# A change to a kernel

A Trainium2 kernel in Tile. Each change is traced through the code before it is run; then its result is given, and at the end why.

## The inputs

From the reference program:

~~~python
kernel_name = 'mk_seq_preln_d2_jaxref_r4_c1d18b'
~~~

The reference program's inputs, by name, type and shape:

~~~text
L0_attn_x: float32 [4, 1024, 256]
L0_attn_w_attn: float32 [256, 768]
L0_attn_b_attn: float32 [768]
L0_attn_w_proj: float32 [256, 256]
L0_attn_b_proj: float32 [256]
L0_ffn_router_w: float32 [256, 4]
L0_ffn_router_b: float32 [4]
L0_ffn_wq: float32 [4, 256, 256]
L0_ffn_bq: float32 [4, 256]
L0_ffn_wk: float32 [4, 256, 256]
L0_ffn_bk: float32 [4, 256]
L0_ffn_wv: float32 [4, 256, 256]
L0_ffn_bv: float32 [4, 256]
L0_ffn_wo: float32 [4, 256, 256]
L0_ffn_bo: float32 [4, 256]
L1_attn_Wq: float32 [256, 256]
L1_attn_Wk: float32 [256, 256]
L1_attn_Wv: float32 [256, 256]
L1_attn_Wo: float32 [256, 256]
L1_ffn_gate_w: float32 [256, 64]
L1_ffn_shared_gate_w: float32 [256, 1]
L1_ffn_shared_gate_up_w: float32 [256, 1024]
L1_ffn_shared_down_w: float32 [512, 256]
L1_ffn_expert_gate_up_w: float32 [64, 256, 256]
L1_ffn_expert_down_w: float32 [64, 128, 256]
~~~

## The kernel

This version passes the check below. Parts that the changes do not touch are left out, as marked.

~~~python
from contextlib import ExitStack
import numpy as np
import concourse.bass as bass
import concourse.tile as tile
from concourse import mybir
from concourse.masks import make_identity
from concourse._compat import with_exitstack
F32 = mybir.dt.float32
BF16 = mybir.dt.bfloat16
U32 = mybir.dt.uint32
I32 = mybir.dt.int32
AF = mybir.ActivationFunctionType
ALU = mybir.AluOpType
AX = mybir.AxisListType
PSUM = bass.MemoryType.PSUM
DRAM = bass.MemoryType.DRAM
P = 128
B, T, C = 4, 1024, 256
H, HD = 16, 16
VW = HD + 1
NG = 4
NT = T // P
NTOK = B * T
E0 = 4
E1, TOPK, CAP = 64, 8, 128
I1, IS = 128, 512
# ... lines 27 to 31 left out
XW = C + E1 + 1
NROW = NTOK + CAP
NSLOT = E1 * CAP
IN_ORDER = {getattr(mybir.EngineType, e) for e in ("PE", "DVE", "Activation")}
class Kernel:
    def __init__(self, ctx, tc, ins, out):
        self.tc, self.nc, self.ins, self.out = tc, tc.nc, ins, out
        nc = self.nc
        self.const = ctx.enter_context(tc.tile_pool(name="const", bufs=1))
        self.xpool = ctx.enter_context(tc.tile_pool(name="x", bufs=1))
        self.npool = ctx.enter_context(tc.tile_pool(name="xnT", bufs=2))
        self.small = ctx.enter_context(tc.tile_pool(name="small", bufs=2))
        self.sent = []
        self.x = []
        self.xnT_of = {}
        for b in range(B):
# ... lines 48 to 50 left out
            self.x.append(t)
        self.ident = self.const.tile([P, P], F32, tag="ident", name="ident")
        make_identity(nc, self.ident)
        self.z = self.const.tile([P, NTOK // P], F32, tag="z", name="z")
    def norm(self, b, ps, rows=None, pool=None):
        nc = self.nc
        x = self.x[b]
        mv = self.small.tile([P, NT, 2], F32, tag="mv", name="mv")
        for i in range(NT):
            st = self.small.tile([P, 6], F32, tag="st", name="st")
            nc.vector.bn_stats(st, x[:, i, :])
            nc.vector.bn_aggr(mv[:, i, :], st)
            if i == 3:
# ... lines 64 to 69 stand in the diff
        shift = self.small.tile([P, NT], F32, tag="shift", name="shift")
        nc.vector.scalar_tensor_tensor(shift, mv[:, :, 0], -1.0, rstd, ALU.mult, ALU.mult)
        xnT = (pool or self.npool).tile([P, 2, T], F32, tag="xnT", name="xnT")
        for h in range(2):
            if rows is None:
                part, here = self.new_rows(4), range(4)
            elif h == 0:
                part, here = rows, range(NT)
            else:
                here = ()
            for i in here:
                k = 4 * h + i
                nc.gpsimd.tensor_scalar(
                    part[:, i, 0:C], x[:, k, :], rstd[:, k : k + 1], shift[:, k : k + 1],
                    ALU.mult, ALU.add,
# ... lines 85 to 89 left out
            pt = ps.tile([P, 2, 4, P], F32, tag="s", name="pt")
            for q in range(4):
                for c in range(2):
                    nc.tensor.transpose(
                        pt[:, c, q, :], part[:, (4 * h if rows is not None else 0) + q, c * P : (c + 1) * P],
                        self.ident,
                    )
            nc.scalar.copy(
                xnT[:, :, h * 512 : (h + 1) * 512], pt.rearrange("p c q t -> p c (q t)")
            )
        self.xnT_of[b] = xnT
    def open_attention(self, ctx):
        tc, nc = self.tc, self.nc
        self.ps = ctx.enter_context(tc.tile_pool(name="ps", bufs=2, space=PSUM))
        self.ps_m = ctx.enter_context(tc.tile_pool(name="ps_m", bufs=3, space=PSUM))
        self.ps_av = ctx.enter_context(tc.tile_pool(name="ps_av", bufs=1, space=PSUM))
        self.qk = ctx.enter_context(tc.tile_pool(name="qk", bufs=3))
        self.pp = ctx.enter_context(tc.tile_pool(name="pp", bufs=6))
        self.p2 = ctx.enter_context(tc.tile_pool(name="p2", bufs=2))
        held = ctx.enter_context(tc.tile_pool(name="held", bufs=1))
        self.v_buf, self.mx_buf = [], []
        for k in range(2):
            v = held.tile([P, NT, H * VW + 32 - VW], F32, tag=f"v{k}", name=f"v{k}")
            nc.gpsimd.memset(v, 1.0)
            self.v_buf.append(v)
            m = held.tile([P, 4, 4, 32], F32, tag=f"mx{k}", name=f"mx{k}")
            nc.vector.memset(m, 0.0)
            self.mx_buf.append(m)
        self.n_v = self.n_mx = 0
        self.ident_b = held.tile([P, P], BF16, tag="ident_b", name="ident_b")
        nc.vector.tensor_copy(self.ident_b, self.ident)
        self.mask_kq = held.tile([P, P], BF16, tag="mask_kq", name="mask_kq")
        nc.gpsimd.memset(self.mask_kq, 0.0)
        nc.gpsimd.affine_select(
            self.mask_kq, self.mask_kq, pattern=[[1, P]], compare_op=ALU.is_ge, fill=NEG, base=0,
            channel_multiplier=-1,
        )
        self.mask = held.tile([P, P], F32, tag="mask", name="mask")
        nc.gpsimd.memset(self.mask, 0.0)
        nc.gpsimd.affine_select(
            self.mask, self.mask, pattern=[[-1, P]], compare_op=ALU.is_ge, fill=NEG, base=0,
            channel_multiplier=1,
# ... lines 132 to 135 left out
    def project(self, w, g, xnT, name, n=NT):
        nc = self.nc
        pt = self.ps.tile([P, 2, 512], F32, tag="s", name=name)
        for h in range((n + 3) // 4):
            wd = min(512, n * P - h * 512)
            for c in range(2):
                nc.tensor.matmul(
                    pt[:, h, 0:wd],
                    lhsT=w[:, c, g * P : (g + 1) * P],
                    rhs=xnT[:, c, h * 512 : h * 512 + wd],
# ... lines 146 to 149 left out
    def project_v(self, w, xnT, v, n=NT):
        nc = self.nc
        for h in range((n + 3) // 4):
            m = min(4, n - 4 * h)
            pt = self.ps.tile([P, 4, C], F32, tag="s", name="pv")
            for q in range(m):
                i = 4 * h + q
                for c in range(2):
                    nc.tensor.matmul(
                        pt[:, q, :],
                        lhsT=xnT[:, c, i * P : (i + 1) * P],
# ... lines 161 to 169 left out
    def out_bias(self, pool, tag, bv, bo, wo):
        nc = self.nc
        col = self.p2.tile([P, 2], F32, tag="bcol", name="bcol")
        nc.sync.dma_start(out=col, in_=bv.rearrange("o (c p) -> p (o c)", p=P))
        rep = self.p2.tile([P, 2, P], F32, tag="brep", name="brep", bufs=1)
        nc.vector.tensor_copy(rep, col.unsqueeze(2).to_broadcast([P, 2, P]))
        row = self.p2.tile([P, C], F32, tag="brow", name="brow", bufs=1)
        nc.sync.dma_start(out=row, in_=bo.to_broadcast([P, C]))
# ... lines 178 to 188 left out
    def units_of(self, job, causal):
# ... lines 190 to 193 left out
        for g in range(NG):
            for k, (at, w) in enumerate(halves):
                nq = w // P
                u = dict(job=job, g=g, k=k, q0=at, nq=nq, es={}, last=k == len(halves) - 1)
                parts = halves[: k + 1] if causal else halves
# ... lines 199 to 208 left out
    def max_width(self, u, step, causal):
        q, half, _ = step
# ... lines 211 to 225 left out
    def both(self, a, b, causal):
        nc = self.nc
        masks, after = [], []
# ... lines 229 to 286 left out
    def set_max(self, u):
# ... lines 288 to 301 left out
        part = u["qk"][0][:, u["q0"] : u["q0"] + nq * P]
# ... lines 303 to 349 left out
    def project_out(self, y, wo, give, n=NT):
        nc = self.nc
        yield
        for h in range((n + 3) // 4):
# ... lines 354 to 363 left out
            po = self.ps.tile([P, 4, C], F32, tag="s", name="po")
# ... lines 365 to 372 left out
    def add_to_x(self, b):
        def give(i, m, po):
            xs = self.x[b][:, i : i + m, :]
            self.nc.vector.tensor_tensor(xs, po, xs, ALU.add)
# ... lines 377 to 380 left out
    def _run_attention(self, jobs, causal):
        units = [u for job in jobs for u in self.units_of(job, causal)]
        ahead, behind, starts = [], [], {}
# ... lines 384 to 393 left out
        def begin(name, u, parts, now=False):
# ... lines 395 to 407 left out
        def divide(u):
            parts = self.divide(u)
# ... lines 410 to 428 left out
        held = []
        ended, divides, slow = [], [], []
        before = 0
# ... lines 432 to 444 left out
        for tick in range(len(ahead) + lead + 4):
# ... lines 446 to 462 left out
            if u is not None and not u["left"]:
                begin("set_max", u, self.set_max(u), True)
            while late and late[0][0] <= tick:
                _, u, kt, half = late.pop(0)
                if (u["g"], u["k"], kt, half) == (0, 0, u["kts"][0], 0):
                    settle(u["job"]["valued"])
                self.times_v(u, kt, half)
                if kt == u["kts"][-1] and half == 1:
# ... lines 471 to 473 left out
                    divides.append(u["divide"])
                    if u["g"] == NG - 1 and u["last"]:
                        begin("finish", u, finish(u))
                        ended.append(u["finish"])
            if b is not None and len(b[0]["es"][b[1][0]]) == 2:
                late += [(tick + 2 + h, b[0], b[1][0], h) for h in range(2)]
            for _ in range((len(running) + 3) // 4):
                parts = running.pop(0)
                if next(parts, self) is not self:
                    running.append(parts)
            if slow and next(slow[0], self) is self:
                slow.pop(0)
# ... lines 486 to 488 left out
        for parts in slow:
            settle(parts)
# ... lines 491 to 498 left out
    def layer0_attn(self):
        tc, nc, ins = self.tc, self.nc, self.ins
        wp, rp = self.w1, self.r1
        wq = self.load_w(wp, "wq", ins["a_wq"], 512)
        wk = self.load_w(wp, "wk", ins["a_wk"], 512)
        wv = self.load_w(wp, "wv", ins["a_wv"], C)
        wo = self.load_w(wp, "wo", ins["a_wo"], C)
# ... lines 506 to 509 left out
        nc.vector.tensor_scalar(bq, bq, 0.25, None, ALU.mult)
        bias = self.out_bias(rp, "a_bias", ins["a_bv"], ins["a_bo"], wo)
        kc = self.p2.tile([P, T], F32, tag="kc", name="kc")
# ... lines 513 to 515 left out
        for b in range(B):
            def prepare(job, b=b):
                yield from self.norm(b, self.ps, self.new_rows())
                job["xnT"] = self.xnT_of[b]
                self.add_bias(b, bias)
            def values(job):
                job["v"] = self.next_v()
                yield from self.project_v(wv, job["xnT"], job["v"])
            def make_qk(job, g):
                qa = self.qk.tile([P, T], F32, tag="qa", name="qa")
                ka = self.qk.tile([P, T], F32, tag="ka", name="ka")
                job["qk", g] = qa, ka
                pq = self.project(wq, g, job["xnT"], "pq")
# ... lines 529 to 532 left out
                pk = self.project(wk, g, job["xnT"], "pk")
                nc.vector.scalar_tensor_tensor(
                    ka, pk, bk[:, g : g + 1], kc, ALU.add, ALU.add
                )
                yield
            def finish(job, b=b):
                yield from self.project_out(job["y"], wo, self.add_to_x(b))
            jobs.append(dict(n=NT, prepare=prepare, make_qk=make_qk, values=values, finish=finish))
            jobs[b]["then"] = self.route0(b)
        self.run_attention(jobs, causal=True)
    def open_ffn(self, ctx):
        tc = self.tc
        self.r1 = ctx.enter_context(tc.tile_pool(name="r1", bufs=1))
        self.got = ctx.enter_context(tc.tile_pool(name="got", bufs=3))
        self.w1 = ctx.enter_context(tc.tile_pool(name="w1", bufs=2))
        dram = ctx.enter_context(tc.tile_pool(name="d1", bufs=1, space=DRAM))
        self.xc = [dram.tile([E0 * T, C], F32, tag=f"xc{b}", name=f"xc{b}") for b in range(B)]
# ... lines 550 to 552 left out
    def ffn_constants(self):
        nc, ins, rp, fp = self.nc, self.ins, self.r1, self.f1
# ... lines 555 to 557 left out
        nc.sync.dma_start(out=self.rb, in_=ins["r_b"].to_broadcast([P, E0]))
        self.tie = rp.tile([P, E0, E0], F32, tag="tie", name="tie")
        nc.gpsimd.memset(self.tie, 1.0)
        nc.gpsimd.affine_select(
            self.tie, self.tie, pattern=[[1, E0], [-1, E0]], compare_op=ALU.is_gt, fill=0.0, base=0,
            channel_multiplier=0,
        )
        self.f_bq = rp.tile([P, E0, NG], F32, tag="bq", name="bq")
        self.f_bk = rp.tile([P, E0, NG], F32, tag="bk", name="bk")
        nc.sync.dma_start(out=self.f_bq, in_=ins["f_bq"])
# ... lines 568 to 585 stand in the diff
        )
        self.base = rp.tile([P, E0], F32, tag="base", name="base")
        nc.gpsimd.iota(
            self.base, pattern=[[T, E0]], base=0, channel_multiplier=0,
            allow_small_or_imprecise_dtypes=True,
        )
        self.tiles = rp.tile([1, NT], F32, tag="tiles", name="tiles")
        nc.gpsimd.iota(
            self.tiles, pattern=[[P, NT]], base=0, channel_multiplier=0,
# ... lines 595 to 598 left out
    def route0(self, b):
        nc, rp, sm = self.nc, self.r1, self.small
        rows = self.new_rows()
        yield from self.norm(b, self.ps, rows)
        xnT = self.xnT_of[b]
# ... lines 604 to 607 left out
        for i in range(NT):
            for c in range(2):
                nc.tensor.matmul(
                    lg[:, i, :], lhsT=xnT[:, c, i * P : (i + 1) * P], rhs=self.rw[:, c, :],
# ... lines 612 to 614 left out
        nc.vector.tensor_tensor(pr, lg, self.rb.unsqueeze(1).to_broadcast([P, NT, E0]), ALU.add)
        yield from self.softmax(pr, pr, E0)
        square = [P, NT, E0, E0]
        of, other = pr.unsqueeze(3).to_broadcast(square), pr.unsqueeze(2).to_broadcast(square)
        gt = sm.tile(square, F32, tag="gt", name="gt")
        nc.vector.tensor_tensor(gt, other, of, ALU.is_gt)
        eq = sm.tile(square, F32, tag="eq", name="eq")
        nc.vector.tensor_tensor(eq, other, of, ALU.is_equal)
        nc.vector.tensor_tensor(eq, eq, self.tie.unsqueeze(1).to_broadcast(square), ALU.mult)
        nc.vector.tensor_tensor(gt, gt, eq, ALU.add)
        rank = sm.tile([P, NT, E0], F32, tag="rank", name="rank")
        nc.vector.tensor_reduce(rank, gt, AX.X, ALU.add)
# ... lines 627 to 630 left out
        for i in range(NT):
            nc.gpsimd.tensor_tensor(counts[:, i + 1, :], counts[:, i, :], mem[:, i, :], ALU.add)
# ... lines 633 to 651 left out
        nc.vector.tensor_tensor(
            more, cnt[0:1, :].unsqueeze(2).to_broadcast([1, E0, NT]),
            self.tiles.unsqueeze(1).to_broadcast([1, E0, NT]), ALU.is_gt,
        )
        nc.vector.tensor_reduce(self.n_of[:, b, :], more, AX.X, ALU.add)
        at = sm.tile([P, NT, E0], F32, tag="at", name="at")
        nc.vector.tensor_tensor(
            at, pc[:, 0:nb].rearrange("p (i e) -> p i e", e=E0),
            self.base.unsqueeze(1).to_broadcast([P, NT, E0]), ALU.add,
# ... lines 661 to 664 left out
        for k in range(2):
            for out, val in ((df, at), (wt, pr)):
                t = sm.tile([P, NT, E0], F32, tag="of_k", name="of_k")
                nc.vector.scalar_tensor_tensor(t, rank, float(k), val, ALU.is_equal, ALU.mult)
                nc.vector.tensor_reduce(out[:, :, k], t, AX.X, ALU.add)
# ... lines 670 to 672 left out
        for i in range(NT):
            for k in range(2):
                nc.vector.tensor_copy(dest[:, i, k : k + 1], df[:, i, k : k + 1])
                d = nc.gpsimd.indirect_dma_start(
                    out=self.xc[b][:, :],
                    out_offset=bass.IndirectOffsetOnAxis(ap=dest[:, i, k : k + 1], axis=0),
                    in_=rows[:, i, :], in_offset=None,
                )
                for o in sent:
                    self.tc.declare_no_dep(
                        d.ins, o.ins, reason="each token has its own places, and so its own rows"
                    )
                sent.append(d)
                yield
    def softmax(self, out, logits, n):
        nc = self.nc
# ... lines 689 to 694 stand in the diff
        nc.vector.reciprocal(m, m)
        nc.vector.tensor_tensor(out, out, m.unsqueeze(2).to_broadcast([P, NT, n]), ALU.mult)
    def layer0_ffn(self):
        tc, nc, ins = self.tc, self.nc, self.ins
        nf = self.small.tile([1, E0], F32, tag="nf", name="nmax")
        nc.vector.tensor_reduce(nf, self.n_of.rearrange("o b e -> o e b"), AX.X, ALU.max)
        n_tiles = self.r1.tile([1, E0], I32, tag="n", name="n")
        nc.vector.tensor_copy(n_tiles, nf)
        def load(e):
            wp = self.w1
            return dict(
                q=self.load_w(wp, "wq", ins["f_wq"][e], 512),
                k=self.load_w(wp, "wk", ins["f_wk"][e], 512),
                v=self.load_w(wp, "wv", ins["f_wv"][e], C),
                o=self.load_w(wp, "wo", ins["f_wo"][e], C),
            )
        w = load(0)
# ... lines 712 to 717 stand in the diff
            )
            for n in tc.Switch(count, NT + 1):
                jobs = [self.expert0(b, e, n, w, bias) for b in range(B)]
                if e == E0 - 1:
                    for b in range(B - 1):
                        jobs[b]["then"] = self.combine0(b)
                if n:
                    self.run_attention(jobs, causal=False)
                else:
                    for job in jobs:
                        for _ in job.get("then", ()):
                            pass
            w = following
    def expert0(self, b, e, n, w, bias):
        nc = self.nc
        cnt = self.routed[b]["cnt"]
        def prepare(job):
            rows = self.new_rows()
            nc.sync.dma_start(
                out=rows[:, 0:n],
                in_=self.xc[b][e * T : e * T + n * P, :].rearrange("(i p) c -> p i c", p=P),
            )
            kc = self.p2.tile([P, T], F32, tag="kc", name="kc")
            nc.gpsimd.iota(
                kc[:, 0 : n * P], pattern=[[1, n * P]], base=0, channel_multiplier=0,
# ... lines 743 to 745 left out
            nc.vector.tensor_scalar(
                kc[:, 0 : n * P], kc[:, 0 : n * P], cnt[:, e : e + 1], self.neg, ALU.is_ge, ALU.mult
# ... lines 748 to 750 left out
            xT = self.npool.tile([P, 2, T], F32, tag="xnT", name="xT")
            for h in range((n + 3) // 4):
                m = min(4, n - 4 * h)
                pt = self.ps.tile([P, 2, 4, P], F32, tag="s", name="pt")
# ... lines 755 to 764 left out
            job["xnT"] = xT
        def values(job):
            job["v"] = self.next_v()
            yield from self.project_v(w["v"], job["xnT"], job["v"], n)
        def make_qk(job, g):
            qa = self.qk.tile([P, T], F32, tag="qa", name="qa")
            ka = self.qk.tile([P, T], F32, tag="ka", name="ka")
            job["qk", g] = qa, ka
            pq = self.project(w["q"], g, job["xnT"], "pq", n)
# ... lines 774 to 777 left out
            pk = self.project(w["k"], g, job["xnT"], "pk", n)
            nc.vector.scalar_tensor_tensor(
                ka[:, 0 : n * P], pk, self.f_bk[:, e, g : g + 1], job["kc"][:, 0 : n * P],
                ALU.add, ALU.add
            )
            yield
        def give(i, m, po):
            os = self.pp.tile([P, 4, C], F32, tag="e", name="os")
            nc.vector.tensor_tensor(
                os[:, 0:m], po, bias.unsqueeze(1).to_broadcast([P, m, C]), ALU.add
            )
            r0 = e * T + i * P
            nc.gpsimd.dma_start(
                out=self.xc[b][r0 : r0 + m * P, :].rearrange("(i p) c -> p i c", p=P), in_=os[:, 0:m]
            )
        return dict(
            n=n, prepare=prepare, make_qk=make_qk, values=values,
            finish=lambda job: self.project_out(job["y"], w["o"], give, n),
        )
    def combine0(self, b):
# ... lines 798 to 801 left out
        def add():
            i, g = got.pop(0)
            xs = self.x[b][:, i, :]
            for k in range(2):
                nc.vector.scalar_tensor_tensor(
                    xs, g[:, k, :], r["wt"][:, i, k : k + 1], xs, ALU.mult, ALU.add
                )
        for i in range(NT):
            g = self.got.tile([P, 2, C], F32, tag="g", name="g")
            for k in range(2):
                at = self.small.tile([P, 1], U32, tag="at_k", name="at_k", bufs=4)
                nc.vector.tensor_copy(at, r["dest"][:, i, k : k + 1])
                nc.gpsimd.indirect_dma_start(
                    out=g[:, k, :], out_offset=None, in_=self.xc[b][:, :],
                    in_offset=bass.IndirectOffsetOnAxis(ap=at, axis=0),
                )
                yield
            got.append((i, g))
            if len(got) > 2:
                add()
        yield
        while got:
            add()
            yield
    def layer1_attn(self):
        tc, nc, ins = self.tc, self.nc, self.ins
        with tc.tile_pool(name="w2", bufs=1) as wp:
            self.rows = wp
# ... lines 830 to 835 left out
            cos = wp.tile([P, T], F32, tag="cos", name="cos")
            sin = wp.tile([P, T], F32, tag="sin", name="sin")
            one = wp.tile([P, 1], F32, tag="one", name="one")
# ... lines 839 to 842 left out
            for b in range(B):
                def prepare(job, b=b):
                    yield from self.norm(b, self.ps)
                    job["xnT"] = self.xnT_of[b]
                def values(job):
                    job["v"] = self.next_v()
                    yield from self.project_v(wv, job["xnT"], job["v"])
                def make_qk(job, g):
                    xnT = job["xnT"]
                    qa = self.qk.tile([P, T], F32, tag="qa", name="qa")
                    ka = self.qk.tile([P, T], F32, tag="ka", name="ka")
                    job["qk", g] = qa, ka
                    for a, w, ws in ((qa, wq, wqs), (ka, wk, wks)):
                        t = self.p2.tile([P, T], F32, tag="kc", name="rot")
                        pa = self.project(w, g, xnT, "pa")
                        if a is qa:
                            nc.vector.scalar_tensor_tensor(a, pa, 0.25, cos, ALU.mult, ALU.mult)
                        else:
                            nc.vector.scalar_tensor_tensor(a, pa, one, cos, ALU.add, ALU.mult)
                        yield
                        pb = self.project(ws, g, xnT, "pb")
                        nc.vector.scalar_tensor_tensor(
                            t, pb, 0.25 if a is qa else 1.0, sin, ALU.mult, ALU.mult
                        )
                        nc.gpsimd.tensor_tensor(a, a, t, ALU.add)
                        yield
                jobs.append(dict(
# ... lines 870 to 872 left out
                if b < B - 1:
                    jobs[b]["then"] = self.dispatch1(b)
            jobs[B - 1]["needs"] = self.combine0(B - 1)
            self.run_attention(jobs, causal=True)
    def open_moe(self, ctx):
        tc, nc, ins = self.tc, self.nc, self.ins
        wp = self.moe = ctx.enter_context(tc.tile_pool(name="m1", bufs=1))
        dram = ctx.enter_context(tc.tile_pool(name="dm", bufs=1, space=DRAM))
        self.xs = [
# ... lines 882 to 887 stand in the diff
            out=self.gw[:, :, 0:E1], in_=ins["g_w"].rearrange("(c p) e -> p c e", p=P)
        )
        nc.sync.dma_start(
            out=self.gw[:, :, E1 : E1 + 1], in_=ins["sg_w"].rearrange("(c p) e -> p c e", p=P)
        )
        self.before = wp.tile([P, P], F32, tag="before", name="before")
        nc.gpsimd.memset(self.before, 1.0)
        nc.gpsimd.affine_select(
            self.before, self.before, pattern=[[1, P]], compare_op=ALU.is_gt, fill=0.0, base=0,
            channel_multiplier=-1,
        )
        self.allones = wp.tile([P, P], F32, tag="allones", name="allones")
        nc.gpsimd.memset(self.allones, 1.0)
        self.first = wp.tile([P, E1], F32, tag="first", name="first")
        nc.gpsimd.iota(
            self.first, pattern=[[CAP, E1]], base=1, channel_multiplier=0,
            allow_small_or_imprecise_dtypes=True,
        )
        self.full = wp.tile([1, 1], I32, tag="full", name="full")
        self.counts = wp.tile([P, NT + 1, E1], F32, tag="counts", name="counts")
        nc.vector.memset(self.counts[:, NT, :], 0.0)
    def temporary(self, name):
# ... lines 910 to 931 stand in the diff
        yield
        yield from self.route1(b, rows, self.xnT_of[b], self.ps_m, self.temporary)
        if b == B - 2:
            self.sgu = self.xpool.tile([P, 2, 2 * IS], F32, tag="x0", name="sgu")
            nc.sync.dma_start(
                out=self.sgu, in_=self.ins["sgu_w"].rearrange("(c p) n -> p c n", p=P)
            )
            self.sdw = self.xpool.tile([P, IS // P, C], F32, tag="x1", name="sdw")
# ... lines 940 to 942 left out
            self.xn0 = self.xpool.tile([P, 2, T], F32, tag="x2", name="xn0")
            nc.sync.dma_start(out=self.xn0, in_=self.xn_d[0])
    def route1(self, b, rows, xnT, pm, temporary):
        nc, sm = self.nc, self.small
        nc.gpsimd.iota(
            rows[:, :, XW - 1], pattern=[[P, NT]], base=b * T, channel_multiplier=1,
# ... lines 949 to 951 left out
        for h in range(2):
            pl = pm.tile([P, 512], F32, tag="t", name="pl")
            lg = pl[:, 0 : 4 * (E1 + 1)].rearrange("p (i e) -> p i e", e=E1 + 1)
            for q in range(4):
                i = 4 * h + q
                for c in range(2):
                    nc.tensor.matmul(
                        lg[:, q, :], lhsT=xnT[:, c, i * P : (i + 1) * P], rhs=self.gw[:, c, :],
                        start=(c == 0), stop=(c == 1),
                    )
            nc.vector.tensor_copy(pr[:, 4 * h : 4 * h + 4, :], lg[:, :, 0:E1])
            nc.vector.tensor_copy(self.z[:, b * NT + 4 * h : b * NT + 4 * h + 4], lg[:, :, E1])
            yield
        yield
        m = sm.tile([P, NT], F32, tag="sm_m", name="sm_m")
# ... lines 967 to 972 stand in the diff
        nc.vector.tensor_reduce(m, pr, AX.X, ALU.add)
        nc.vector.reciprocal(m, m)
        nc.vector.tensor_tensor(pr, pr, m.unsqueeze(2).to_broadcast(wide), ALU.mult)
        yield
        mem = temporary("mem")
        v8 = sm.tile([P, NT, TOPK], F32, tag="v8", name="v8")
        for i in range(NT):
# ... lines 980 to 986 left out
        for i in range(NT):
            nc.gpsimd.tensor_tensor(counts[:, i + 1, :], counts[:, i, :], mem[:, i, :], ALU.add)
        total = sm.tile([P, NT], F32, tag="total", name="total")
        nc.vector.tensor_reduce(total, v8, AX.X, ALU.add)
        nc.vector.reciprocal(total, total)
        nc.vector.tensor_tensor(pr, pr, mem, ALU.mult)
        yield
        nc.vector.tensor_tensor(
            rows[:, :, C : C + E1], pr, total.unsqueeze(2).to_broadcast(wide), ALU.mult
# ... lines 996 to 1006 left out
        pce = pc.rearrange("p (i e) -> p i e", e=E1)
        nc.vector.scalar_tensor_tensor(mem, pce, float(CAP), mem, ALU.is_lt, ALU.mult)
        slot = temporary("slot")
        nc.vector.tensor_tensor(slot, pce, self.first.unsqueeze(1).to_broadcast(wide), ALU.add)
        nc.vector.tensor_tensor(slot, slot, mem, ALU.mult)
        yield
        last = b == B - 1
        none = sm.tile([P, NT, TOPK], F32, tag="none", name="none")
        nc.gpsimd.iota(
            none, pattern=[[P * TOPK, NT], [P, TOPK]],
            base=NSLOT + 1 + (0 if last else b * T * TOPK),
            channel_multiplier=1, allow_small_or_imprecise_dtypes=True,
        )
        s8 = sm.tile([P, NT, TOPK], F32, tag="s8", name="s8")
        for i in range(NT):
            nc.vector.max(s8[:, i, :], slot[:, i, :])
        lost = sm.tile([P, NT, TOPK], F32, tag="lost", name="lost")
        nc.vector.scalar_tensor_tensor(lost, s8, 0.5, none, ALU.is_lt, ALU.mult)
        nc.vector.tensor_tensor(lost, lost, s8, ALU.add)
        dest = sm.tile([P, NT, TOPK], U32, tag="dest", name="dest")
        yield
        if b == B - 2:
            pf = pm.tile([P, 512], F32, tag="t", name="pf")
            nc.tensor.matmul(
                pf[:, 0:E1], lhsT=self.allones, rhs=counts[:, NT, :], start=True, stop=True
            )
            least = sm.tile([P, 1], F32, tag="least", name="least")
            nc.vector.tensor_reduce(least, pf[:, 0:E1], AX.X, ALU.min)
            nc.vector.tensor_scalar(least, least, float(CAP), None, ALU.is_ge)
            nc.vector.tensor_copy(self.full, least[0:1, :])
        yield
        for i in range(NT):
            for k in range(TOPK):
                at = dest[:, i, k : k + 1]
                nc.vector.tensor_scalar(at, lost[:, i, k : k + 1], -1.0, None, ALU.add)
                d = nc.gpsimd.indirect_dma_start(
                    out=self.xs[int(last)][:, :],
                    out_offset=bass.IndirectOffsetOnAxis(ap=at, axis=0),
                    in_=rows[:, i, :], in_offset=None,
                )
                for o in self.sent:
                    self.tc.declare_no_dep(
                        d.ins, o.ins, reason="a slot is one token's; the rows behind are used once"
# ... lines 1050 to 1061 stand in the diff
                        pgu[:, k, :],
                        lhsT=self.sgu[:, c, k * IS + f * P : k * IS + (f + 1) * P],
                        rhs=xs[:, c, :],
# ... lines 1065 to 1076 stand in the diff
                    po[:, q, :], lhsT=act[:, f, q * P : (q + 1) * P],
                    rhs=self.sdw[:, f, :], start=(f == 0), stop=(f == IS // P - 1),
# ... lines 1079 to 1085 stand in the diff
        with ExitStack() as ctx:
# ... lines 1087 to 1136 stand in the diff
                yield
                pg = pm.tile([P, 512], F32, tag="t", name="pg")
                for i in range(NT):
                    for c in range(2):
                        nc.tensor.matmul(
                            pg[:, i : i + 1], lhsT=xnT[:, c, i * P : (i + 1) * P],
                            rhs=self.gw[:, c, E1 : E1 + 1], start=(c == 0), stop=(c == 1),
                        )
                nc.vector.tensor_copy(self.z[:, last * NT :], pg[:, 0:NT])
                yield
            def load_weights(e):
                gu = ep.tile([P, 2, 2 * I1], F32, tag="gu", name="gu")
                nc.sync.dma_start(out=gu, in_=ins["e_gu"][e].rearrange("(c p) f -> p c f", p=P))
                dn = ep.tile([P, C], F32, tag="dn", name="dn")
                nc.sync.dma_start(out=dn, in_=ins["e_dn"][e])
                weights[e] = gu, dn
            def load_tokens(e, xs):
# ... lines 1154 to 1160 stand in the diff
                for c in range(2):
                    nc.tensor.transpose(
                        pt[:, c * P : (c + 1) * P], xg[:, c * P : (c + 1) * P], self.ident
                    )
                xT = p4.tile([P, 2 * P], F32, tag="xT", name="xT")
                nc.scalar.copy(xT, pt[:, 0 : 2 * P])
                idx = p8.tile([P, 1], U32, tag="idx", name="idx")
                nc.vector.tensor_copy(idx, xg[:, XW - 1 : XW])
                yield
                ph = pm.tile([P, 512], F32, tag="t", name="ph")
                for c in range(2):
                    nc.tensor.matmul(
                        ph[:, 0 : 2 * I1], lhsT=xT[:, c * P : (c + 1) * P], rhs=gu[:, c, :],
                        start=(c == 0), stop=(c == 1),
                    )
                sl = p4.tile([P, I1], F32, tag="sle", name="sle")
                nc.scalar.activation(sl, ph[:, 0:I1], AF.Silu)
                ac = p4.tile([P, I1], F32, tag="ace", name="ace")
                nc.vector.tensor_tensor(ac, sl, ph[:, I1 : 2 * I1], ALU.mult)
                yield
                pa = pm.tile([P, 512], F32, tag="t", name="pa3")
                nc.tensor.transpose(pa[:, 0:P], ac, self.ident)
                aT = p4.tile([P, P], F32, tag="aT", name="aT")
                nc.scalar.copy(aT, pa[:, 0:P])
                yield
                po = pm.tile([P, 512], F32, tag="t", name="poe")
# ... lines 1187 to 1201 stand in the diff
                    load_weights(e)
                for step in range(E1 + 3):
                    if step + 3 < E1:
# ... lines 1205 to 1227 stand in the diff
            )
# ... lines 1229 to 1246 stand in the diff
    k = Kernel(ctx, tc, ins, out)
    k.open_moe(ctx)
    with ExitStack() as att:
        k.open_attention(att)
        k.open_ffn(att)
        with (
            tc.tile_pool(name="f1", bufs=1) as k.f1,
            tc.tile_pool(name="rows", bufs=2) as k.rows,
# ... lines 1255 to 1259 left out
def _strips(w):
    w = np.asarray(w)
    out = np.zeros((*w.shape[:-1], H, 32), w.dtype)
    out[..., :HD] = w.reshape(*w.shape[:-1], H, HD)
    return out.reshape(*w.shape[:-1], H * 32)
def _by_row(v, bias_row=None, max_row=0.0):
    v = v.reshape(H, 32).copy()
    if bias_row is not None:
        v[:, ROW_BIAS] = bias_row
    v[:, ROW_MAX] = max_row
    return np.ascontiguousarray(v.reshape(NG, P).T)
def _swapped(w):
    return w.reshape(w.shape[0], -1, 2)[:, :, ::-1].reshape(w.shape)
def _constants():
    row = np.arange(P) % 32
    pos = np.arange(T, dtype=np.float32)
    pos_rows = np.zeros((P, T), np.float32)
    pos_rows[row == ROW_BIAS] = pos
    pos_rows[row == ROW_MAX] = 1.0
    half = HD // 2
    inv = np.float32(10000.0) ** (-np.arange(0, half, dtype=np.float32) * np.float32(2.0) / np.float32(HD))
    ang = pos[None, :] * inv.astype(np.float32)[:, None]
    cos_rows = np.zeros((P, T), np.float32)
    sin_rows = np.zeros((P, T), np.float32)
# ... lines 1284 to 1292 left out
def _layout(i):
# ... lines 1294 to 1297 left out
    d = dict(
# ... lines 1299 to 1308 left out
        b_wq=_strips(n["L1_attn_Wq"].T), b_wqs=_strips(_swapped(n["L1_attn_Wq"].T)),
        b_wk=_strips(n["L1_attn_Wk"].T), b_wks=_strips(_swapped(n["L1_attn_Wk"].T)),
        b_wv=n["L1_attn_Wv"].T, b_wo=n["L1_attn_Wo"].T,
# ... lines 1312 to 1317 left out
def build(arrays):
    import concourse.bacc as bacc
    nc = bacc.Bacc("TRN2", target_bir_lowering=False, num_devices=1)
    ins = {
        k: nc.dram_tensor(f"in_{k}", a.shape, mybir.dt.from_np(a.dtype), kind="ExternalInput").ap()
        for k, a in arrays.items()
    }
    out = nc.dram_tensor("out_rows", (NROW, C), F32, kind="ExternalOutput").ap()
# ... lines 1326 to 1328 left out
def kernel(**inputs):
    from concourse.bass_utils import run_bass_kernel_spmd as _run
# ... lines 1331 to 1333 left out
    return r.results[0]["out_rows"][:NTOK].reshape(B, T, C)
~~~

## The check

Each version is built for the chip and then run in the instruction-level simulator with its race detector on. The run must end, and the outputs must be finite and agree with the reference within bounds. A version can fail by a data race, a semaphore race, a deadlock, NaN or inf, wrong values, a read of memory that it has not written, or a refusal by the build. The simulator fills memory that was never written with NaN and refuses most reads of bytes that still belong to an earlier tile. Tile gives a tile its slot at its first write; tiles of one tag take their slots in the order in which the code first writes them, while other ready work may be reordered; a deadlock over slots is found when the kernel is built.

## Change 1, to the kernel above

~~~diff
--- before.py
+++ after.py
@@ -64,6 +64,7 @@
                 yield
         rstd = self.small.tile([P, NT], F32, tag="rstd", name="rstd")
         nc.vector.tensor_scalar(rstd, mv[:, :, 1], EPS, None, ALU.add)
+        yield
         nc.scalar.activation(rstd, rstd, AF.Sqrt)
         yield
         nc.vector.reciprocal(rstd, rstd)
@@ -568,18 +569,14 @@
         nc.sync.dma_start(out=self.f_bk, in_=ins["f_bk"])
         nc.vector.tensor_scalar(self.f_bq, self.f_bq, 0.5, None, ALU.mult)
         self.n_of = rp.tile([1, B, E0], F32, tag="n_of", name="n_of")
-        empty = self.empty(fp)
+        empty = self.empty(fp, (B - 1) * T)
         zeros = empty[:, 0:C]
+        self.unfilled = empty
         for b in range(B):
             nc.sync.dma_start(
                 out=self.xc[b].rearrange("(i p) c -> p i c", p=P),
                 in_=zeros.unsqueeze(1).to_broadcast([P, E0 * NT, C]),
             )
-        nc.sync.dma_start(
-            out=self.xs[0][0:NSLOT, :].rearrange("(e p) c -> p e c", p=P),
-            in_=empty.unsqueeze(1).to_broadcast([P, E1, XW]),
-        )
-        nc.sync.dma_start(out=self.out[NTOK:NROW, :], in_=zeros)
         nc.gpsimd.affine_select(
             self.before, self.before, pattern=[[1, P]], compare_op=ALU.is_gt, fill=0.0, base=0,
             channel_multiplier=-1,
@@ -689,6 +686,7 @@
         m = self.small.tile([P, NT], F32, tag="sm_m", name="sm_m")
         nc.vector.tensor_reduce(m, logits, AX.X, ALU.max)
         nc.vector.tensor_tensor(out, logits, m.unsqueeze(2).to_broadcast([P, NT, n]), ALU.subtract)
+        yield
         nc.scalar.activation(out, out, AF.Exp)
         yield
         nc.vector.tensor_reduce(m, out, AX.X, ALU.add)
@@ -712,6 +710,18 @@
         for e in range(E0):
             bias = self.out_bias(self.f1, f"bias{e}", ins["f_bv"][e], ins["f_bo"][e], w["o"])
             following = load(e + 1) if e + 1 < E0 else None
+            if e == 0:
+                zeros = self.unfilled[:, 0:C]
+                nc.sync.dma_start(
+                    out=self.xs[0][0:NSLOT, :].rearrange("(e p) c -> p e c", p=P),
+                    in_=self.unfilled.unsqueeze(1).to_broadcast([P, E1, XW]),
+                )
+                nc.sync.dma_start(
+                    out=self.sums[1].rearrange("(i p) c -> p i c", p=P),
+                    in_=zeros.unsqueeze(1).to_broadcast([P, (B - 1) * NT + 1, C]),
+                )
+                nc.sync.dma_start(out=self.sums[0][(B - 1) * T :, :], in_=zeros)
+                nc.sync.dma_start(out=self.out[NTOK:NROW, :], in_=zeros)
             count = nc.values_load(
                 n_tiles[0:1, e : e + 1], min_val=0, max_val=NT,
                 skip_runtime_bounds_check_because="a sum of NT comparisons",
@@ -882,6 +892,9 @@
             dram.tile([NSLOT + n * T * TOPK, XW], F32, tag=f"xs{k}", name=f"xs{k}")
             for k, n in enumerate((B - 1, 1))
         ]
+        self.sums = [
+            dram.tile([(B - 1) * T + CAP, C], F32, tag=f"sum{k}", name=f"sum{k}") for k in range(2)
+        ]
         self.xn_d = [dram.tile([P, 2, T], F32, tag=f"xn{b}", name=f"xn{b}") for b in range(B - 1)]
         self.gw = wp.tile([P, 2, E1 + 1], F32, tag="gw", name="gw")
         nc.sync.dma_start(
@@ -910,22 +923,22 @@
         return self.got.tile([P, 2, C], F32, tag="g", name=name).rearrange(
             "p k c -> p (k c)"
         ).rearrange("p (i e) -> p i e", e=E1)
-    def empty(self, pool):
+    def empty(self, pool, spare):
         nc = self.nc
         empty = pool.tile([P, XW], F32, tag="empty", name="empty")
         nc.gpsimd.memset(empty, 0.0)
         nc.gpsimd.iota(
-            empty[:, XW - 1 : XW], pattern=[[0, 1]], base=NTOK, channel_multiplier=1,
+            empty[:, XW - 1 : XW], pattern=[[0, 1]], base=spare, channel_multiplier=1,
             allow_small_or_imprecise_dtypes=True,
         )
         return empty
-    def half(self, b, h):
+    def half(self, of, b, h):
         r0 = b * T + h * 512
-        return self.out[r0 : r0 + 512, :].rearrange("(q p) c -> p q c", p=P)
+        return of[r0 : r0 + 512, :].rearrange("(q p) c -> p q c", p=P)
     def dispatch1(self, b):
         nc = self.nc
         for h in range(2):
-            nc.sync.dma_start(out=self.half(b, h), in_=self.x[b][:, 4 * h : 4 * h + 4, :])
+            nc.sync.dma_start(out=self.half(self.sums[0], b, h), in_=self.x[b][:, 4 * h : 4 * h + 4, :])
         rows = self.rows.tile([P, NT, XW], F32, tag="rowsx", name="rowsx")
         yield from self.norm(b, self.ps, rows)
         nc.sync.dma_start(out=self.xn_d[b], in_=self.xnT_of[b])
@@ -967,6 +980,7 @@
         wide = [P, NT, E1]
         nc.vector.tensor_reduce(m, pr, AX.X, ALU.max)
         nc.vector.tensor_tensor(pr, pr, m.unsqueeze(2).to_broadcast(wide), ALU.subtract)
+        yield
         nc.scalar.activation(pr, pr, AF.Exp)
         yield
         yield
@@ -1050,12 +1064,11 @@
                     )
                 self.sent.append(d)
                 yield
-    def shared_half(self, b, h, xnT, os_pool, give):
-        nc, p2, ps = self.nc, self.p3, self.ps3
+    def shared_up(self, h, xnT, act):
+        nc = self.nc
         xs = xnT[:, :, h * 512 : (h + 1) * 512]
-        act = p2.tile([P, IS // P, 512], F32, tag="act", name="act")
         for f in range(IS // P):
-            pgu = ps.tile([P, 2, 512], F32, tag="s", name="pgu")
+            pgu = self.ps3.tile([P, 2, 512], F32, tag="s", name="pgu")
             for k in range(2):
                 for c in range(2):
                     nc.tensor.matmul(
@@ -1065,12 +1078,13 @@
                         start=(c == 0),
                         stop=(c == 1),
                     )
-            sl = p2.tile([P, 512], F32, tag="sl", name="sl")
+            sl = self.p3.tile([P, 512], F32, tag="sl", name="sl")
             nc.scalar.activation(sl, pgu[:, 0, :], AF.Silu)
             nc.vector.tensor_tensor(act[:, f, :], sl, pgu[:, 1, :], ALU.mult)
             yield
-        po = ps.tile([P, 4, C], F32, tag="s", name="po3")
-        os = p2.tile([P, 4, C], F32, tag="os", name="os")
+    def shared_down(self, b, h, act, sig, to, add):
+        nc = self.nc
+        po = self.ps3.tile([P, 4, C], F32, tag="s", name="po3")
         for q in range(4):
             for f in range(IS // P):
                 nc.tensor.matmul(
@@ -1079,7 +1093,12 @@
                 )
             if q == 1:
                 yield
-        give(b, h, po, os)
+        for q in range(4):
+            k = b * NT + 4 * h + q
+            nc.vector.scalar_tensor_tensor(
+                to[:, q, :], po[:, q, :], sig[:, k : k + 1], add[:, q, :], ALU.mult, ALU.add
+            )
+        nc.sync.dma_start(out=self.half(self.out, b, h), in_=to)
         yield
     def layer1_ffn(self):
         tc, nc, ins, out = self.tc, self.nc, self.ins, self.out
@@ -1087,50 +1106,47 @@
             ps = self.ps3 = ctx.enter_context(tc.tile_pool(name="ps3", bufs=2, space=PSUM))
             pm = ctx.enter_context(tc.tile_pool(name="ps3m", bufs=4, space=PSUM))
             wp = ctx.enter_context(tc.tile_pool(name="w3", bufs=1))
-            ep = ctx.enter_context(tc.tile_pool(name="e3", bufs=6))
-            p2 = self.p3 = ctx.enter_context(tc.tile_pool(name="p3", bufs=2))
+            ep = ctx.enter_context(tc.tile_pool(name="e3", bufs=4))
+            p2 = ctx.enter_context(tc.tile_pool(name="p3", bufs=4))
+            self.p3 = ctx.enter_context(tc.tile_pool(name="p3s", bufs=2))
             p4 = ctx.enter_context(tc.tile_pool(name="p4", bufs=4))
-            p8 = ctx.enter_context(tc.tile_pool(name="p8", bufs=8))
+            p8 = ctx.enter_context(tc.tile_pool(name="p8", bufs=6))
             xp = ctx.enter_context(tc.tile_pool(name="xnT3", bufs=2))
             rows = wp.tile([P, NT, XW], F32, tag="rowsx", name="rowsx")
             sig = wp.tile([P, NTOK // P], F32, tag="sig", name="sig")
             last = B - 1
-            adds, stores = [], []
-            def apart(a, others):
-                for o in others:
-                    tc.declare_no_dep(a.ins, o.ins, reason="no slot holds a token of this batch")
-            def gated(b, h, po, os):
-                for q in range(4):
-                    k = b * NT + 4 * h + q
-                    nc.vector.scalar_tensor_tensor(
-                        os[:, q, :], po[:, q, :], sig[:, k : k + 1], self.x[b][:, 4 * h + q, :],
-                        ALU.mult, ALU.add,
-                    )
-                d = nc.sync.dma_start(out=self.half(b, h), in_=os)
-                apart(d, adds)
-                stores.append(d)
-            def added(b, h, po, os):
-                k = b * NT + 4 * h
-                nc.vector.tensor_tensor(
-                    os, po, sig[:, k : k + 4].unsqueeze(2).to_broadcast([P, 4, C]), ALU.mult
-                )
-                nc.gpsimd.dma_start(out=self.half(b, h), in_=os, accum_op=ALU.add)
+            acts = ctx.enter_context(tc.tile_pool(name="acts", bufs=2 * (B - 1)))
+            held = []
+            def sum_tile():
+                return p2.tile([P, 4, C], F32, tag="sum", name="sum")
             def shared():
                 k = last * NT
                 nc.scalar.activation(sig[:, 0:k], self.z[:, 0:k], AF.Sigmoid)
+                xnT = self.xn0
                 for b in range(B):
-                    if b == 0:
-                        xnT = self.xn0
-                    elif b < last:
-                        xnT = ahead.pop(0)
-                    else:
-                        xnT = self.xnT_of[b]
+                    if b == last:
                         nc.scalar.activation(sig[:, k : k + NT], self.z[:, k : k + NT], AF.Sigmoid)
+                        for h in range(2):
+                            act = wp.tile([P, IS // P, 512], F32, tag="act", name="act")
+                            yield from self.shared_up(h, self.xnT_of[b], act)
+                            x = self.x[b][:, 4 * h : 4 * h + 4, :]
+                            yield from self.shared_down(b, h, act, sig, sum_tile(), x)
+                        continue
                     if b + 1 < last:
-                        ahead.append(xp.tile([P, 2, T], F32, tag="xnT", name="xnT"))
-                        nc.sync.dma_start(out=ahead[-1], in_=self.xn_d[b + 1])
+                        after = xp.tile([P, 2, T], F32, tag="xnT", name="xnT")
+                        nc.sync.dma_start(out=after, in_=self.xn_d[b + 1])
                     for h in range(2):
-                        yield from self.shared_half(b, h, xnT, p2, gated if b == last else added)
+                        act = acts.tile([P, IS // P, 512], F32, tag="act", name="act")
+                        yield from self.shared_up(h, xnT, act)
+                        held.append((b, h, act))
+                    xnT = after
+            def together():
+                for b, h, act in held:
+                    parts = [sum_tile() for _ in self.sums]
+                    for part, of in zip(parts, self.sums):
+                        nc.sync.dma_start(out=part, in_=self.half(of, b, h))
+                    nc.gpsimd.tensor_tensor(parts[0], parts[0], parts[1], ALU.add)
+                    yield from self.shared_down(b, h, act, sig, parts[1], parts[0])
             def norm_last():
                 yield from self.norm(last, ps, rows)
                 xnT = self.xnT_of[last]
@@ -1154,7 +1170,7 @@
                 xg = ep.tile([P, XW], F32, tag="xg", name="xg")
                 nc.sync.dma_start(out=xg, in_=xs[e * CAP : (e + 1) * CAP, :])
                 tokens[e] = xg
-            def expert(e):
+            def expert(e, to):
                 gu, dn = weights.pop(e)
                 xg = tokens.pop(e)
                 pt = pm.tile([P, 512], F32, tag="t", name="pt3")
@@ -1187,15 +1203,13 @@
                 nc.tensor.matmul(po[:, 0:C], lhsT=aT, rhs=dn, start=True, stop=True)
                 ye = p8.tile([P, C], F32, tag="ye", name="ye")
                 nc.vector.tensor_scalar(ye, po[:, 0:C], xg[:, C + e : C + e + 1], None, ALU.mult)
-                d = nc.gpsimd.indirect_dma_start(
-                    out=out[:, :], out_offset=bass.IndirectOffsetOnAxis(ap=idx[:, 0:1], axis=0),
+                of = to[e % len(to)]
+                nc.gpsimd.indirect_dma_start(
+                    out=of[:, :], out_offset=bass.IndirectOffsetOnAxis(ap=idx[:, 0:1], axis=0),
                     in_=ye, in_offset=None, compute_op=ALU.add,
                 )
-                if adds is not None:
-                    apart(d, stores)
-                    adds.append(d)
-                yield
-            def experts(xs):
+                yield
+            def experts(xs, to):
                 live = []
                 for e in range(3):
                     load_tokens(e, xs)
@@ -1205,23 +1219,25 @@
                         load_tokens(step + 3, xs)
                         load_weights(step + 3)
                     if step < E1:
-                        live.append(expert(step))
+                        live.append(expert(step, to))
                     for parts in live:
                         next(parts)
                     if step >= 3:
                         live.pop(0)
                     yield
-            weights, tokens, ahead = {}, {}, []
+            weights, tokens = {}, {}
             with tc.manual_schedule(engines={mybir.EngineType.PE}):
-                rest, normed, steps = shared(), norm_last(), experts(self.xs[0])
+                rest, normed, steps = shared(), norm_last(), experts(self.xs[0], self.sums)
                 for k in range(4):
                     next(rest)
                 for k, _ in enumerate(steps):
-                    if k % 4 < 3:
+                    if k % 2 == 0:
                         next(rest, None)
                     next(normed, None)
                 for _ in rest:
                     pass
+                for _ in together():
+                    pass
             flag = nc.values_load(
                 self.full[0:1, 0:1], min_val=0, max_val=1,
                 skip_runtime_bounds_check_because="a comparison's result",
@@ -1229,18 +1245,17 @@
             for full in tc.Switch(flag, 2):
                 if full:
                     continue
-                adds = None
                 with tc.manual_schedule(engines={mybir.EngineType.PE}):
                     nc.sync.dma_start(
                         out=self.xs[1][0:NSLOT, :].rearrange("(e p) c -> p e c", p=P),
-                        in_=self.empty(wp).unsqueeze(1).to_broadcast([P, E1, XW]),
+                        in_=self.empty(wp, NTOK).unsqueeze(1).to_broadcast([P, E1, XW]),
                     )
                     def temporary(name):
-                        return p2.tile([P, NT, E1], F32, tag=name, name=name)
+                        return wp.tile([P, NT, E1], F32, tag=name, name=name)
                     self.sent = []
                     for _ in self.route1(last, rows, self.xnT_of[last], pm, temporary):
                         pass
-                    for _ in experts(self.xs[1]):
+                    for _ in experts(self.xs[1], [out]):
                         pass
 @with_exitstack
 def tile_kernel(ctx, tc, ins, out):
~~~

### Trace

1. The hunks, in order.
- `norm`: a `yield` between the Vector add into `rstd` and the `Sqrt`.
- `ffn_constants`: `empty(fp, (B - 1) * T)`, kept as `self.unfilled`; the fills of `xs[0]` and the tail of `out` leave.
- `softmax`: a `yield` before `Exp`.
- `layer0_ffn`: at e == 0, fills of `xs[0]`, `sums[1]`, the tail of `sums[0]`, the tail of `out`.
- `open_moe`: two DRAM tiles `sums`, [3200, 256].
- `empty` and `half` get a parameter; `dispatch1` stores x to `sums[0]`.
- `route1`: a `yield` before `Exp`.
- `shared_half` becomes `shared_up` and `shared_down`.
- `layer1_ffn`: pools e3 6→4, p3 2→4, new p3s and acts, p8 8→6; `together`; `experts(xs, to)`; pacing `k % 2 == 0`; Switch branch with `[out]` and temporaries in `wp`.

2. Indices into `sums`. The tile has 3*1024 + 128 = 3200 rows. Empty slots carry `base=spare` = 3072 plus the partition: 3072..3199. Tokens of batches 0..2 carry `b*T` plus position: 0..3071. All are in bounds, and a scatter of 128 rows holds 128 different ones, as the Trainium skill's DMA page demands for accumulating scatters. For `xs[1]`, `empty(wp, NTOK)` gives 4096..4223 and `out` has NROW = 4224 rows; tokens of batch 3 go to 3072..4095 of `out`. Consistent.

3. Who writes `sums` before they are read? `sums[1]` in full: 3200/128 = 25 = `(B - 1) * NT + 1`, from a [P, 25, C] broadcast. `sums[0]` rows 0..3071: `dispatch1(b)` for b = 0, 1, 2, two 512-row halves each, since `then` is set for `b < B - 1`. The tail: `sums[0][(B - 1) * T :, :]`, 128 rows from the [128, 256] zeros. The zeros are columns 0..255 of `empty`; the iota touches only column 320. No byte is left unwritten.

4. Does the fill of `xs[0]` still come before its scatters? The fill is now in `layer0_ffn`; the scatters are in `route1`, called from `dispatch1`, a `then` of `layer1_attn`. The fill is traced first, and the `declare_no_dep` there covers only scatters in `self.sent`, so the write-after-write edge to the fill remains. The source tile is in `f1`, which `out_bias(self.f1, ...)` uses in the same loop, so it is open. Closed.

5. Removed `apart`. It lifted dependencies between expert scatters and stores to `out`. Expert scatters now go to `sums[e % 2]` while `shared` stores only rows 3072..4095 of `out`: different tensors. Within one sum each accumulate is ordered behind the former by the tracked write dependency, none being waived. The skill's DMA page warns that overlapping accumulates lose additions; here e = 0, 2, ... stay in sequence on `sums[0]`, e = 1, 3, ... on `sums[1]`. `together` reads both after all are traced, so the reads wait. The Switch branch accumulates into `out` after its stores, again undeclared apart.

6. Pacing: does `shared` reach batch 3 before `norm_last` has set `xnT_of[3]`? That dict already has an old entry from layer 0, so an early arrival would use a stale tile. `shared_up` yields 4 times; six halves make 24. Four `next(rest)` come first, so 20 more fall at k = 0, 2, ..., 38, and k = 40 enters b = 3. `normed` has by then had 40 steps. Its printed yields are one near i == 3, one after the add, one after `Sqrt`, then those around `pg`; five lines in each of the two `h` trips are left out and can add only a few. The norm and the copy to `z` are emitted well before k = 40. Closed. `rest` needs 24 + 2*(4 + 2) = 36 yields and gets 4 + 34, so it ends in the loop.

7. Which xnT do batches use? b = 0: `xn0`, with `after` loading `xn_d[1]`. b = 1: that tile, with `after` loading `xn_d[2]`. b = 2: that tile, no new load. Two xp slots serve two tiles. `xn0`, `sgu` and `sdw` overlay x[2], x[0], x[1], whose contents now sit in `sums[0]`; nothing later reads x[0..2], and batch 3 reads x[3].

8. Slots in e3: can four slots deadlock under the fixed PE order? `load_tokens(step + 3)` at step s writes xg[s+3], wanting xg[s-1], whose last read is `ye` in the fourth part of expert s-1, at step s+2. The load is traced before that read, so it must wait. The first PE use of xg[s+3] is at step s+3, after PE's last work for expert s-1 at step s+2. Trip s = 10: xg[13] waits for expert 9's `ye` at step 12; its transposes come at step 13. Only PE is fixed by `engines={PE}`, other ready work may pass the load, and no cycle forms. `gu` is let go sooner; `dn` at the fourth part too, on the same argument. First trips: e = 0..2 are preloaded and step 0 loads 3, filling four slots. Last: steps 61..66 load nothing. p8 with six: idx[s] wants idx[s-6], scattered at step s-3. Closed.

9. Other slots. `acts`: 2*(B-1) = 6 tiles, one per held half, none reused. The `wp` tile `act` for batch 3, h = 1 wants h = 0 released, whose last readers are the `shared_down` matmuls, earlier on PE. `sum`: four slots; a half of `together` takes two and frees them after the add, four multiply-adds and the store; first writes are in tile order, parts[0] then parts[1]. `po` may be half written across its yield, but norm's `pt` tiles are traced before the first `po`, and each is written and copied without a yield. No cycle. PSUM: 2*2 + 4 = 8 banks, as before.

10. Operands in `together`. The GpSimd add has SBUF tiles only. It writes parts[0] and reads parts[1]; then `shared_down` reads parts[0] as `add` and overwrites parts[1] as `to`, a tracked write-after-read. The multiply-add has one PSUM input, `po`, plus a [P,1] scalar and an SBUF tensor: legal. Value: (x + even experts) + odd experts + sigmoid*shared, the same sum. `sig[:, 0:24]` is written at the start of `shared`, 24..31 at b = 3.

11. SBUF bytes per partition in this phase. w3: 10272 + 128 + 8192 + 1312 + three temporaries 6144 (a third, `pr`, assumed) = 26048. acts 49152. e3 4*4384 = 17536. p3 16384. p3s 4096. p4 10240. p8 6*1056 = 6336. xnT3 16384. Subtotal 146176. Outside: x 32768, npool 16384, const 640, m1 about 4160. Sum 200128. Printed `small` tags are about 3.1 KiB, times two, some 6.3 KiB. That gives about 206500, against about 208 KiB = 212992. Some `small` tags stand in lines left out; known sizes there (128 to 160 bytes each) add about 1 KiB. It fits with roughly 5 KiB over, not fully provable.

12. The new yields. `rstd` and `sm_m` have two slots; `slow` advances only `slow[0]`, so one route runs beside one `prepare`. Neither code path reads the tile between the halves, and `slow` is settled at the end. The lines that settle `prepare` are left out.

13. Temporaries in `wp` with one buffer: `mem` and `slot` are distinct tags, each asked for once in the printed lines. Closed as far as printed.

14. Weighing: no fault was found. The riskiest new access is the read of `sums` in `together`, closed by the complete fills and the undeclared-apart scatters; space is the tightest residual. The forecast is a pass.

Verdict before the run: it passes the check (chance of passing: 82 in 100).

### Result

The version passed the check.

## Why change 1 passed

A near version read memory that it had not written, or went out of bounds:

~~~text
RuntimeError: Attempt to read data for sbuf tensor z_80 (id: 11) accessed memory that's uninitialized
~~~

From that version to this one:

~~~diff
--- before.py
+++ after.py
@@ -1099,5 +1099,5 @@
                 to[:, q, :], po[:, q, :], sig[:, k : k + 1], add[:, q, :], ALU.mult, ALU.add
             )
-        d = nc.sync.dma_start(out=self.half(self.out, b, h), in_=to)
+        nc.sync.dma_start(out=self.half(self.out, b, h), in_=to)
         yield
     def layer1_ffn(self):
@@ -1124,5 +1124,5 @@
                 nc.scalar.activation(sig[:, 0:k], self.z[:, 0:k], AF.Sigmoid)
                 xnT = self.xn0
-                for b in (0, last, *range(1, last)):
+                for b in range(B):
                     if b == last:
                         nc.scalar.activation(sig[:, k : k + NT], self.z[:, k : k + NT], AF.Sigmoid)
@@ -1232,5 +1232,5 @@
                     next(rest)
                 for k, _ in enumerate(steps):
-                    if k % 2 == 0 or k < 24:
+                    if k % 2 == 0:
                         next(rest, None)
                     next(normed, None)
~~~

The easiest place to break is batch 3's gate. `shared` reads `self.z[:, k : k + NT]`, columns 24 to 31. Before the Switch only `norm_last` writes them, by `nc.vector.tensor_copy(self.z[:, last * NT :], pg[:, 0:NT])`. The two generators are interleaved only by the Python loop. From the code and the message, the deciding rule is that a read traced before its write gets no dependency on it and finds unwritten bytes.

With `for b in range(B)` three batches come first: 3 * 2 * 4 = 24 yields. Four `next(rest)` calls precede the loop. With `if k % 2 == 0`, call 25 falls at k = 40, after 40 calls of `normed`.

The near version put `last` second, after eight yields, and its `k < 24` advanced `rest` on every early step. Call 9 came at k = 4, before that step's `next(normed, None)`, so `normed` had had four calls. At least four yields stand before the copy: three printed in `norm` and the one before `pg`. The Sigmoid was therefore traced first. The message names `z_80` as uninitialized, which fits; it does not name the reading instruction, so that one is likely. Changing only the order or only the pacing was not run.

On a chip. No chip run of this version is shown, and a pass in the simulator leaves that open.

The trace in hindsight. The forecast was right. Step 6 decided it: it placed batch 3 at k = 40, after the copy to `z`. It framed the danger as a stale `xnT_of[3]`; in the near version the `z` read comes first. Step 6 is also false in "an old entry from layer 0": `prepare` in `layer1_attn` runs `self.norm(b, self.ps)` for every b, so by then the entry for batch 3 is the one from layer 1's attention.

Step 11 is false in "some 6.3 KiB": the printed `small` tags come to 2976 bytes in two slots plus 128 for `at_k`, 6080 bytes in all, so the sum is 206208 rather than "about 206500".

The result settles that the space suffices and the smaller pools build. Step 6's bound on yields in `norm` rested on left-out lines, as did step 11's third temporary and extra `small` tags, step 12's settling of `prepare`, and step 13.

To carry over. When interleaved generators share a tile and a change alters their order or pacing, count the `next` calls up to the first read and check that the other generator has already traced the write.
